# A change to a kernel

A Trainium2 kernel in Tile. Each change is traced through the code before it is run; then its result is given, and at the end why.

## The inputs

From the reference program:

~~~python
kernel_name = 'mk_cond_seq_d4_seqx_r4_2796f5'
~~~

The reference program's inputs, by name, type and shape:

~~~text
x: float32 [4, 512, 288]
cond_1152: float32 [4, 288]
L0_cond_w_adaln: float32 [288, 1728]
L0_cond_b_adaln: float32 [1728]
L0_cond_w_qkv: float32 [288, 864]
L0_cond_b_qkv: float32 [864]
L0_cond_w_proj: float32 [288, 288]
L0_cond_b_proj: float32 [288]
L0_cond_w_gate: float32 [288, 4]
L0_cond_w1: float32 [4, 288, 1152]
L0_cond_b1: float32 [4, 1152]
L0_cond_w2: float32 [4, 1152, 288]
L0_cond_b2: float32 [4, 288]
L1_cond_W_qkv: float32 [288, 864]
L1_cond_b_qkv: float32 [864]
L1_cond_W_proj: float32 [288, 288]
L1_cond_b_proj: float32 [288]
L1_cond_W_fc1: float32 [288, 1152]
L1_cond_b_fc1: float32 [1152]
L1_cond_W_fc2: float32 [1152, 288]
L1_cond_b_fc2: float32 [288]
L1_cond_W_ada: float32 [288, 1728]
L1_cond_b_ada: float32 [1728]
L2_cond_qkv_w: float32 [288, 864]
L2_cond_qkv_b: float32 [864]
L2_cond_proj_w: float32 [288, 288]
L2_cond_proj_b: float32 [288]
L2_cond_fc1_w: float32 [288, 1152]
L2_cond_fc1_b: float32 [1152]
L2_cond_fc2_w: float32 [1152, 288]
L2_cond_fc2_b: float32 [288]
L2_cond_ada_w: float32 [288, 1728]
L2_cond_ada_b: float32 [1728]
L3_cond_qkv_w: float32 [288, 864]
L3_cond_qkv_b: float32 [864]
L3_cond_out_w: float32 [288, 288]
L3_cond_out_b: float32 [288]
L3_cond_w1: float32 [288, 1152]
L3_cond_b1: float32 [1152]
L3_cond_w2: float32 [1152, 288]
L3_cond_b2: float32 [288]
L3_cond_ada_w: float32 [288, 1728]
L3_cond_ada_b: float32 [1728]
~~~

## The kernel

This version passes the check below.

~~~python
from contextlib import ExitStack
import numpy as np
import concourse.bass as bass
import concourse.tile as tile
from concourse import mybir
from concourse._compat import with_exitstack
from concourse.masks import make_identity
F32 = mybir.dt.float32
AF = mybir.ActivationFunctionType
ALU = mybir.AluOpType
AX = mybir.AxisListType
B, S, C = 4, 512, 288
NH, HD = 16, 18
NE = 4
FF = 4 * C
P = 128
KP = 96
NK = C // KP
HP = 32
HG = P // HP
NG = NH // HG
NT = B * S // P
TB = S // P
NF = FF // P
NL = 4
EPS = 1e-6
ONE = HD
SCALE = HD**-0.5
OVER_HEADS = 2
KF = 2
RC = C - KF * P
NR = 3
CX = KF * P + NR * RC
HO = HD + 1
LEAD = 6
N_UNITS = B * NG
N_STEPS = N_UNITS * TB
ATT_GAPS = 2 * (LEAD + N_STEPS + 1)
MLP_GAPS = 2 * NF
TRIOS = [[0, 1, 2], [3, 4, 5], [6, 7, 8]]
DUOS = [[0, 1], [2, 3], [4, 5], [6, 7], [8]]
@with_exitstack
def tile_dit_blocks(ctx: ExitStack, tc: tile.TileContext, x_in, cond_t, sel_den, sel_b, w_gate, layers, out):
    nc = tc.nc
    const = ctx.enter_context(tc.tile_pool(name="const", bufs=1))
    wpool = ctx.enter_context(tc.tile_pool(name="wpool", bufs=1))
    work = ctx.enter_context(tc.tile_pool(name="work", bufs=2))
    small = ctx.enter_context(tc.tile_pool(name="small", bufs=2))
    psum = ctx.enter_context(tc.tile_pool(name="psum", bufs=1, space=bass.MemoryType.PSUM))
    dram = ctx.enter_context(tc.tile_pool(name="dram", bufs=2, space=bass.MemoryType.DRAM))
    ctx.enter_context(tc.manual_schedule())
    banks = psum.tile([P, 8, 512], F32, name="banks")
    n_layers = len(layers)
    flow = {"now": 0, "turn": 0, "others": (6, 7), "stream": None, "credit": 0.0, "rate": 0.0, "next uses": False}
    ready = {}
    products, lanes, loads = [], [], []
    open_product, open_lane, open_load = [], [], []
    WAIT = "wait"
    BANK = "bank"
    def mark(key, delay=1):
        ready[key] = flow["now"] + delay
    def other():
        flow["turn"] += 1
        free = flow["others"]
        return banks[:, free[flow["turn"] % len(free)], :]
    def task(where, due, reads, gen):
        where.append((due, reads, gen))
        where.sort(key=lambda item: item[0])
    def take(where, late_only):
        for i, (due, reads, gen) in enumerate(where):
            if late_only and due > flow["now"]:
                return None
            if all(ready.get(key, 1 << 30) <= flow["now"] for key in reads):
                return where.pop(i)
        return None
    def fill(where, started, us):
        while True:
            if not started:
                item = take(where, us <= 0)
                if item is None:
                    return
                started.append(item)
            if us <= 0 and started[0][0] > flow["now"]:
                return
            try:
                took = next(started[0][2])
            except StopIteration:
                started.pop()
                continue
            if took is WAIT:
                return
            us -= took
    def gap(us):
        flow["now"] += 1
        used = flow["next uses"]
        before = flow["turn"]
        fill(products, open_product, 0.0 if used else us)
        used = used or flow["turn"] != before or bool(open_product)
        fill(lanes, open_lane, 0.5)
        fill(loads, open_load, 1000.0)
        if flow["stream"] is not None:
            flow["credit"] = min(flow["credit"] + flow["rate"], 2 * flow["rate"])
            close()
            while flow["credit"] > 0:
                cost = next(flow["stream"], None)
                flow["next uses"] = False
                if cost is None:
                    flow["stream"] = None
                    break
                if cost is BANK:
                    if used:
                        flow["next uses"] = True
                        break
                    used = True
                    continue
                flow["credit"] -= 1.0 if cost is WAIT else cost
    def rebase(start):
        for key in ready:
            ready[key] += start - flow["now"]
        flow["now"] = start
    def close():
        while open_product:
            if next(open_product[0][2], None) is None:
                open_product.pop()
    silu_c = const.tile([P, KF + 1, B], F32, name="silu_c")
    nc.sync.dma_start(silu_c[:, :KF, :], cond_t[: KF * P, :].rearrange("(k p) b -> p k b", p=P))
    nc.sync.dma_start(silu_c[:RC, KF, :], cond_t[KF * P :, :])
    selb = const.tile([P, B, P], F32, name="selb")
    x = const.tile([P, NT, C], F32, name="x")
    wg = const.tile([P, KF + 1, NE], F32, name="wg")
    ident = const.tile([P, P], F32, name="ident")
    make_identity(nc, ident)
    ones = const.tile([P, P], F32, name="ones")
    nc.gpsimd.memset(ones, 1.0)
    minus_half = const.tile([P, TB], F32, name="minus_half")
    nc.gpsimd.memset(minus_half, -0.5)
    mxs = [const.tile([P, TB, HG, HP], F32, name=f"mx{i}") for i in range(2)]
    for t in mxs:
        nc.gpsimd.memset(t, 0.0)
    nc.scalar.activation(silu_c[:, :KF], silu_c[:, :KF], AF.Silu)
    nc.scalar.activation(silu_c[:RC, KF], silu_c[:RC, KF], AF.Silu)
    w_att = {l: {} for l in range(n_layers)}
    def load_attention(l, parts=1):
        w, t = layers[l], w_att[l]
        wqk = wpool.tile([P, NK * 2 * NG * P], F32, tag="wqk", name=f"wqk{l}")
        if l == OVER_HEADS:
            t["wqkv"] = wqk[:, : NK * 3 * C].rearrange("p (k f) -> p k f", k=NK)
            nc.sync.dma_start(t["wqkv"][:KP], w["wqkv"].rearrange("(k p) f -> p k f", p=KP))
            nc.sync.dma_start(t["wqkv"][KP : KP + 1, NK - 1, :], w["bqkv"])
        else:
            wv = wpool.tile([P, NK, C], F32, tag="wv", name=f"wv{l}")
            t["wqk"] = wqk[:KP].rearrange("p (k s f) -> p k s f", k=NK, s=2)
            src = w["wqk"].rearrange("(k p) s f -> p k s f", p=KP)
            t["bqk"] = wpool.tile([P, 2, NG], F32, tag="bqk", name=f"bqk{l}")
            nc.sync.dma_start(t["bqk"], w["bqk"])
            if parts > 1:
                for s in range(2):
                    nc.sync.dma_start(t["wqk"][:, :, s, :P], src[:, :, s, :P])
            t["wv"] = wv[:KP]
            nc.sync.dma_start(t["wv"], w["wv"].rearrange("(k p) f -> p k f", p=KP))
            t["bv"] = wpool.tile([P, C], F32, tag="bv", name=f"bv{l}")
            nc.sync.dma_start(t["bv"], w["bv"].partition_broadcast(P))
            if parts > 1:
                for s in range(2):
                    nc.sync.dma_start(t["wqk"][:, :, s, P:], src[:, :, s, P:])
            else:
                nc.sync.dma_start(t["wqk"], src)
        mark(("loaded", l), 6)
        yield 0.0
    def load_projection(l):
        w, t = layers[l], w_att[l]
        wp = wpool.tile([P, NG, C], F32, tag="wp", name=f"wp{l}")
        t["wp"] = wp
        if l == OVER_HEADS:
            nc.sync.dma_start(wp[:KP, :NK, :], w["wp"].rearrange("(k p) f -> p k f", p=KP))
            nc.sync.dma_start(wp[KP : KP + 1, NK - 1, :], w["bp"])
        else:
            nc.sync.dma_start(wp, w["wp"].rearrange("(g p) f -> p g f", p=P))
        mark(("projection", l), 6)
        yield 0.0
    def scale_queries(l):
        nc.vector.tensor_scalar_mul(w_att[l]["bqk"][:, 0, :], w_att[l]["bqk"][:, 0, :], SCALE)
        mark(("weights", l))
        yield 0.2
    w_mlp = {}
    def load_mlp(l, e):
        w = layers[l]
        f = 3 * P
        t = w_mlp[l, e] = {"w1": [], "w2": []}
        for i in range(NF // 3):
            w1 = wpool.tile([P, KF * f + P], F32, tag="w1", bufs=4, name=f"w1_{l}_{e}_{i}")
            full = w1[:, : KF * f].rearrange("p (k f) -> p k f", k=KF)
            rest = w1[:, KF * f :]
            cols = slice(i * f, (i + 1) * f)
            nc.sync.dma_start(full, w["w1"][e, : KF * P, cols].rearrange("(k p) f -> p k f", p=P))
            for j in range(3):
                at = i * f + j * P
                nc.sync.dma_start(rest[j * RC : (j + 1) * RC, :], w["w1"][e, KF * P :, at : at + P])
            t["w1"].append((full, rest))
            w2 = wpool.tile([P, 3, C], F32, tag="w2", bufs=4, name=f"w2_{l}_{e}_{i}")
            nc.sync.dma_start(w2, w["w2"][e, cols, :].rearrange("(n p) c -> p n c", p=P))
            t["w2"].append(w2)
            if i == 0:
                t["b1"] = wpool.tile([P, NF], F32, tag="b1", bufs=2, name=f"b1_{l}_{e}")
                nc.sync.dma_start(t["b1"], w["b1"][e])
                t["b2"] = wpool.tile([P, C], F32, tag="b2", bufs=2, name=f"b2_{l}_{e}")
                for r in range(TB):
                    nc.sync.dma_start(t["b2"][r * HP : r * HP + 1, :], w["b2"][e : e + 1, :])
            yield 0.0
    mods, gates, rows_of, w_mod = {}, {}, {}, {}
    def load_modulation(l, half, kinds):
        w = layers[l]
        if kinds.start == 0:
            w_mod[l, half] = (
                wpool.tile([P, KF + 1, 3 * C], F32, tag="wada", name=f"wa_{l}_{half}"),
                wpool.tile([P, C], F32, tag="bada", name=f"bada_{l}_{half}"),
            )
        wa, bada = w_mod[l, half]
        at = slice(kinds.start * C, kinds.stop * C)
        src = slice((3 * half + kinds.start) * C, (3 * half + kinds.stop) * C)
        nc.sync.dma_start(wa[:, :KF, at], w["wada"][: KF * P, src].rearrange("(k p) f -> p k f", p=P))
        nc.sync.dma_start(wa[:RC, KF, at], w["wada"][KF * P :, src])
        for kind in kinds:
            src = slice((3 * half + kind) * C, (3 * half + kind + 1) * C)
            nc.sync.dma_start(bada[kind * HP : kind * HP + B, :], w["bada"][:, src].partition_broadcast(B))
        mark(("ada", l, half, kinds.stop), 6)
    def load_next_modulation(l, half):
        if half == 0:
            load_modulation(l, 1, range(3))
        elif l + 1 < n_layers:
            load_modulation(l + 1, 0, range(3))
    def mod_product(l, half, kinds):
        wa, bada = w_mod[l, half]
        if kinds.start == 0:
            rows_of[l, half] = small.tile([P, CX], F32, tag="row", name=f"row_{l}_{half}")
        row = rows_of[l, half]
        pr = other()
        for k in range(KF + 1):
            rows = slice(0, P if k < KF else RC)
            for kind in kinds:
                nc.tensor.matmul(
                    pr[kind * HP : kind * HP + B, :C], silu_c[rows, k, :],
                    wa[rows, k, kind * C : (kind + 1) * C], start=k == 0, stop=k == KF,
                )
        for kind in kinds:
            at = slice(kind * HP, kind * HP + B)
            nc.vector.tensor_tensor(row[at, :C], pr[at, :C], bada[at, :], ALU.add)
            if kind < 2 and half == 1:
                nc.gpsimd.tensor_copy(
                    row[at, C:].rearrange("p (r c) -> p r c", c=RC),
                    row[at, KF * P : C].unsqueeze(1).to_broadcast([B, NR - 1, RC]),
                )
        if kinds.stop == 3:
            mark(("gate row", l, half), 2)
            load_next_modulation(l, half)
    def modulation(l, half, kinds=range(3)):
        mod_product(l, half, kinds)
        yield 2.0
        if half == 0:
            parts = [(k * KP, KP) for k in range(NK)]
        else:
            parts = [(k * P, P) for k in range(KF)] + [(KF * P, NR * RC)]
        row = rows_of[l, half]
        mod = mods[l, half] = wpool.tile([P, 2, KF + 1, B], F32, tag=f"mod{half}", bufs=2, name=f"mod_{l}_{half}")
        if half == 0 and l == OVER_HEADS:
            nc.gpsimd.memset(mod[KP : KP + 1, 0], 0.0)
            nc.gpsimd.memset(mod[KP : KP + 1, 1], 1.0)
        yield 0.5
        for kind in range(2):
            at = slice(kind * HP, kind * HP + B)
            pt = other()
            for k, (c0, n) in enumerate(parts):
                nc.tensor.transpose(pt[:n, k * B : (k + 1) * B], row[at, c0 : c0 + n], ident[at, at])
            for k, (c0, n) in enumerate(parts):
                nc.vector.tensor_scalar_add(mod[:n, kind, k], pt[:n, k * B : (k + 1) * B], float(kind))
            yield 0.5
        mark(("mod", l, half))
    def gate_product(l, half):
        mod_product(l, half, range(2, 3))
        yield 1.5
    def gating(l, half):
        row = rows_of[l, half]
        gate = gates[l, half] = wpool.tile([P, B, C], F32, tag=f"gate{half}", name=f"gate_{l}_{half}")
        at = slice(2 * HP, 2 * HP + B)
        for b in range(B):
            pg = other()
            nc.tensor.matmul(pg[:, :C], selb[at, b, :], row[at, :C], start=True, stop=True)
            nc.scalar.copy(gate[:, b, :], pg[:, :C])
            yield 0.5
        mark(("gate", l, half))
    xh, ht = {}, {}
    held = []
    def norm(l, half, b):
        key = (l, half, b)
        n = f"{l}_{half}_{b}"
        mv = small.tile([P, TB, 2], F32, tag="mv", name=f"mv_{n}")
        for t in range(TB):
            st = small.tile([P, 6], F32, tag="st", bufs=4, name=f"st_{n}_{t}")
            nc.vector.bn_stats(st, x[:, b * TB + t, :])
            nc.vector.bn_aggr(mv[:, t, :], st)
            yield 0.6
        rstd = small.tile([P, TB], F32, tag="rstd", name=f"rstd_{n}")
        nc.vector.tensor_scalar_add(rstd, mv[:, :, 1], EPS)
        nc.gpsimd.tensor_tensor(rstd, rstd, minus_half, ALU.pow)
        while held:
            yield WAIT
        held.append(key)
        xh[key] = work.tile([P, TB, CX], F32, tag="xh", bufs=1, name=f"xh_{n}")
        yield 0.6
        for t in range(TB):
            nc.vector.tensor_scalar(
                xh[key][:, t, :C], x[:, b * TB + t, :], mv[:, t, 0:1], rstd[:, t : t + 1], ALU.subtract, ALU.mult
            )
            if t < TB - 1:
                yield 0.6
        if half == 1:
            nc.gpsimd.tensor_copy(
                xh[key][:, :, C:].rearrange("p t (r c) -> p t r c", c=RC),
                xh[key][:, :, KF * P : C].unsqueeze(2).to_broadcast([P, TB, NR - 1, RC]),
            )
        elif l == OVER_HEADS:
            nc.gpsimd.memset(xh[key][:, :, C : C + 1], 1.0)
        mark(("xh",) + key)
        yield 0.6
    def chunks(l, half, b):
        key = (l, half, b)
        mod = mods[l, half]
        if half == 0:
            ht[key] = work.tile([P, NK, S], F32, tag="ht", bufs=2, name=f"ht_{l}_{half}_{b}")
        else:
            ht[key] = work.tile([P, NK, S], F32, tag="hm", bufs=4, name=f"ht_{l}_{half}_{b}")
        for k in range(NK):
            if half == 0:
                at, n = k * KP, KP + (1 if l == OVER_HEADS and k == NK - 1 else 0)
            else:
                at, n = k * P, P if k < KF else CX - KF * P
            to = other()
            for t in range(TB):
                nc.tensor.transpose(to[:n, t * P : (t + 1) * P], xh[key][:, t, at : at + n], ident)
            nc.scalar.activation(
                ht[key][:n, k, :], to[:n, :], AF.Identity, bias=mod[:n, 0, k, b : b + 1],
                scale=mod[:n, 1, k, b : b + 1],
            )
            if k == NK - 1:
                held.remove(key)
                mark(("ht",) + key)
            yield 0.5
    def add_gated(t0, n, pp, gate, name, cw=None):
        b = t0 // TB
        upd = work.tile([P, 2, C], F32, tag="upd", bufs=2, name=f"upd_{name}")
        if cw is None:
            nc.vector.tensor_tensor(
                upd[:, :n, :], pp, gate[:, b : b + 1, :].to_broadcast([P, n, C]), ALU.mult
            )
        else:
            for j in range(n):
                nc.vector.scalar_tensor_tensor(
                    upd[:, j, :], pp[:, j, :], cw[:, t0 + j : t0 + j + 1], gate[:, b, :], ALU.mult, ALU.mult
                )
        nc.gpsimd.tensor_tensor(x[:, t0 : t0 + n, :], x[:, t0 : t0 + n, :], upd[:, :n, :], ALU.add)
    def heads(va):
        return va[:, :, : NH * HO].rearrange("p t (h d) -> p t h d", d=HO)
    def attention(l, start):
        w = w_att[l]
        PACE = (0.8, 2.0)
        qk, sums, done, ex, rec = {}, {}, {}, {}, {}
        ring = [0]
        WEIGHTS = banks[:, 3:5, :]
        SUMS = banks[:, 5, :]
        vas, counts = [], [0] * B
        def at_step(s):
            return start + 2 * (LEAD + s) + 1
        def constants():
            va = work.tile([P, TB, NH * HO + HP - HO], F32, tag="va", bufs=1, name=f"va_{l}")
            vas.append(va)
            nc.gpsimd.memset(va, 0.0)
            nc.gpsimd.memset(heads(va)[:, :, :, ONE : ONE + 1], 1.0)
            mark(("va", l))
            yield 0.5
        def count(b):
            counts[b] += 1
            if counts[b] == TB + NG:
                mark(("first products", l, b))
        def product(to, st, mv, us):
            for k in range(NK):
                nc.tensor.matmul(to, st(k), mv(k), start=k == 0, stop=k == NK - 1)
                if k < NK - 1:
                    yield us
        def values(b, t):
            pv = other()[:, :C]
            h = ht[l, 0, b]
            yield from product(pv, lambda k: h[:KP, k, t * P : (t + 1) * P], lambda k: w["wv"][:, k, :], 0.48)
            nc.vector.tensor_tensor(
                heads(vas[0])[:, t, :, :HD],
                pv.rearrange("p (h d) -> p h d", d=HD),
                w["bv"].rearrange("p (h d) -> p h d", d=HD),
                ALU.add,
            )
            count(b)
            yield 0.48
        def queries_keys(u):
            b, g = divmod(u, NG)
            h = ht[l, 0, b]
            t = work.tile([P, 2, S], F32, tag="qk", bufs=4, name=f"qk_{l}_{u}")
            for s in range(2):
                pq = other()
                yield from product(pq, lambda k: w["wqk"][:, k, s, g * P : (g + 1) * P], lambda k: h[:KP, k, :], 0.86)
                nc.scalar.activation(
                    t[:, s, :], pq, AF.Identity, bias=w["bqk"][:, s, g : g + 1], scale=1.0 if s else SCALE
                )
                if s == 0:
                    yield 0.86
            qk[u] = t
            count(b)
            yield 0.86
        def score(to, u, c, of, j):
            r = slice(j * HP, (j + 1) * HP)
            nc.tensor.matmul(to, qk[u][r, of, c * P : (c + 1) * P], qk[u][r, 1 - of, :], start=True, stop=True)
        def max_bank():
            ring[0] = (ring[0] + 1) % 3
            return banks[:, ring[0], :]
        def scores(step, half):
            maxima, weights = 0 <= step + LEAD < N_STEPS, 0 <= step < N_STEPS
            if maxima:
                mu, mc = divmod(step + LEAD, TB)
                pm = [max_bank() for _ in range(2)]
                for j in range(2):
                    score(pm[j], mu, mc, 0, 2 * half + j)
            if weights:
                wu, wc = divmod(step, TB)
                for j in range(2):
                    score(WEIGHTS[:, j, :], wu, wc, 1, 2 * (1 - half) + j)
                e = work.tile([P, 2, S], F32, tag="ex", bufs=4, name=f"ex_{l}_{step}_{half}")
                nc.scalar.activation(e, WEIGHTS, AF.Exp)
                ex[step, 1 - half] = e
                if half == 1 and wc == TB - 1:
                    mark(("qk free", l, wu), 0)
            if maxima:
                for j in range(2):
                    h = 2 * half + j
                    nc.vector.tensor_reduce(mxs[mu % 2][:, mc, h, ONE : ONE + 1], pm[j], AX.X, ALU.max)
                if half == 1 and mc == TB - 1:
                    mark(("maxima", l, mu))
        def set_maxima(u):
            pm = other()
            for c in range(TB):
                nc.tensor.transpose(
                    pm[:, c * P : (c + 1) * P], mxs[u % 2][:, c].rearrange("p j d -> p (j d)"), ident
                )
            nc.vector.tensor_tensor(qk[u][:, 0, :], pm, qk[u][:, 0, :], ALU.add)
            yield 0.5
        def sum_values(step):
            if not 0 <= step < N_STEPS:
                return
            u, c = divmod(step, TB)
            b, g = divmod(u, NG)
            for j in range(HG):
                at = (g * HG + j) * HO
                nc.tensor.matmul(
                    SUMS[j * HP : (j + 1) * HP, :], vas[0][:, c, at : at + HP], ex[step, j // 2][:, j % 2, :],
                    start=c == 0, stop=c == TB - 1,
                )
            if g == NG - 1:
                mark(("values free", l, b, c), 0)
            if c == TB - 1:
                done[u] = work.tile([P, S], F32, tag="ot", bufs=7, name=f"ot_{l}_{u}")
                nc.scalar.copy(done[u], SUMS)
                mark(("sums", l, u))
        def denominators(u):
            pd = other()
            for c in range(TB):
                nc.tensor.transpose(pd[:, c * P : (c + 1) * P], done[u][:, c * P : (c + 1) * P], ident)
            r1 = small.tile([P, TB, HG, 1], F32, tag="r1", name=f"r1_{l}_{u}")
            nc.vector.reciprocal(
                r1, pd.rearrange("p (c j d) -> p c j d", c=TB, j=HG)[:, :, :, ONE : ONE + 1]
            )
            rec[u] = work.tile([P, TB, HG, HP], F32, tag="rec", bufs=1, name=f"rec_{l}_{u}")
            nc.gpsimd.tensor_copy(rec[u], r1.to_broadcast([P, TB, HG, HP]))
            mark(("reciprocals", l, u), 2)
            yield 0.5
        def normalise(u):
            pd = other()
            for c in range(TB):
                nc.tensor.transpose(
                    pd[:, c * P : (c + 1) * P], rec[u][:, c].rearrange("p j d -> p (j d)"), ident
                )
            nc.vector.tensor_tensor(done[u], pd, done[u], ALU.mult)
            mark(("outputs", l, u))
            yield 0.5
        def project(b, t):
            pp = other()[:, :C]
            for g in range(NG):
                nc.tensor.matmul(
                    pp, done[b * NG + g][:, t * P : (t + 1) * P], w["wp"][:, g, :], start=g == 0, stop=g == NG - 1
                )
                if g < NG - 1:
                    yield 0.48
            add_gated(b * TB + t, 1, pp.unsqueeze(1), gates[l, 0], f"a_{l}_{b}_{t}")
            if t == TB - 1:
                mark(("x", l, 1, b))
            yield 0.48
        def steps():
            flow["others"] = (6, 7)
            for step in range(-LEAD, N_STEPS + 1):
                scores(step, 0)
                sum_values(step - 1)
                gap(PACE[0])
                scores(step, 1)
                gap(PACE[1])
            close()
        prev = l - 1
        idle = [] if l == 0 else [("over heads", prev)] if prev == OVER_HEADS else [("values free", prev, B - 1, TB - 1)]
        task(lanes, at_step(-LEAD) - 20, idle, constants())
        if l > 0:
            task(loads, at_step(-LEAD) - 20, [("first products", prev, B - 1)], load_attention(l))
            task(loads, at_step(-LEAD) - 20, [("x", prev, 1, B - 1)], load_projection(l))
        task(lanes, at_step(-LEAD) - 20, [("loaded", l)], scale_queries(l))
        for b in range(B):
            s0 = b * NG * TB
            last = s0 + NG * TB
            task(lanes, at_step(s0 - LEAD - 6), [("x", l, 0, b)], norm(l, 0, b))
            free = [("first products", l, b - 2)] if b >= 2 else []
            task(products, at_step(s0 - LEAD - 4), [("xh", l, 0, b), ("mod", l, 0)] + free, chunks(l, 0, b))
            for t in range(TB):
                free = ("va", l) if b == 0 else ("values free", l, b - 1, t)
                task(products, at_step(s0 + t - 1), [("ht", l, 0, b), ("weights", l), free], values(b, t))
                task(
                    products, at_step(last + 11 + t if b + 1 < B else last),
                    [("outputs", l, b * NG + g) for g in range(NG)] + [("gate", l, 0), ("projection", l)], project(b, t),
                )
            for g in range(NG):
                u, s = b * NG + g, s0 + g * TB
                free = [("qk free", l, u - 4)] if u >= 4 else idle
                task(products, at_step(s - LEAD - 1), [("ht", l, 0, b), ("weights", l)] + free, queries_keys(u))
                task(products, at_step(s + TB - LEAD + 1), [("maxima", l, u)], set_maxima(u))
                task(products, at_step(s + TB + 3), [("sums", l, u)], denominators(u))
                task(products, at_step(s + TB + 5), [("reciprocals", l, u)], normalise(u))
        return steps
    def attention_over_heads(l):
        w = w_att[l]
        GH = 4
        QUERIES = banks[:, 6, :]
        qkv, sc, pv, o, scratch, rt = {}, {}, {}, {}, {}, {}
        tiles = [(b, t) for b in range(B) for t in range(TB)]
        def kept(i, s):
            b, t = tiles[i]
            h = ht[l, 0, b]
            to = QUERIES[:, :C] if s == 0 else other()[:, :C]
            for k in range(NK):
                n = KP + (1 if k == NK - 1 else 0)
                nc.tensor.matmul(
                    to, h[:n, k, t * P : (t + 1) * P], w["wqkv"][:n, k, s * C : (s + 1) * C],
                    start=k == 0, stop=k == NK - 1,
                )
            if s == 1:
                qkv[i] = work.tile([P, 2, NH, HD], F32, tag="qk", bufs=4, name=f"kv_{l}_{i}")
            if s:
                nc.scalar.activation(
                    qkv[i][:, s - 1].rearrange("p h d -> p (h d)"), to, AF.Copy, scale=SCALE if s == 1 else 1.0
                )
        def weigh(i, g):
            hs = slice(g * GH, (g + 1) * GH)
            if g == 0:
                sc[i] = work.tile([P, NH, NH], F32, tag="hs", bufs=3, name=f"hs_{l}_{i}")
            prod = work.tile([P, GH, NH, HD], F32, tag="va", bufs=1, name=f"pq_{l}_{i}_{g}")
            nc.vector.tensor_tensor(
                prod,
                QUERIES[:, :C].rearrange("p (h d) -> p h d", d=HD)[:, hs, :].unsqueeze(2).to_broadcast([P, GH, NH, HD]),
                qkv[i][:, 0].unsqueeze(1).to_broadcast([P, GH, NH, HD]),
                ALU.mult,
            )
            nc.vector.tensor_reduce(sc[i][:, hs, :], prod, AX.X, ALU.add)
        def shift(i):
            top = small.tile([P, NH, 1], F32, tag="ht1", name=f"ht1_{l}_{i}")
            nc.vector.tensor_reduce(top, sc[i], AX.X, ALU.max)
            nc.vector.tensor_tensor(sc[i], sc[i], top.to_broadcast([P, NH, NH]), ALU.subtract)
        def weighted(i, g):
            hs = slice(g * GH, (g + 1) * GH)
            prod = work.tile([P, GH, HD, NH], F32, tag="ex", bufs=4, name=f"pv_{l}_{i}_{g}")
            nc.gpsimd.tensor_tensor(
                prod,
                sc[i][:, hs, :].unsqueeze(2).to_broadcast([P, GH, HD, NH]),
                qkv[i][:, 1].rearrange("p h d -> p d h").unsqueeze(1).to_broadcast([P, GH, HD, NH]),
                ALU.mult,
            )
            pv[i, g] = prod
        def summed(i, g):
            hs = slice(g * GH, (g + 1) * GH)
            if g == 0:
                o[i] = work.tile([P, NH, HD], F32, tag="ho", name=f"ho_{l}_{i}")
            nc.vector.tensor_reduce(o[i][:, hs, :], pv.pop((i, g)), AX.X, ALU.add)
        def finish(i):
            b, t = tiles[i]
            if t == 0:
                scratch[b] = dram.tile([NH, S, HD], F32, tag="scratch", name=f"scratch_{l}_{b}")
            den = small.tile([P, NH, 1], F32, tag="hd1", name=f"hd1_{l}_{i}")
            nc.vector.tensor_reduce(den, sc[i], AX.X, ALU.add)
            nc.vector.reciprocal(den, den)
            nc.gpsimd.tensor_tensor(o[i], o[i], den.to_broadcast([P, NH, HD]), ALU.mult)
            nc.sync.dma_start(scratch[b][:, t * P : (t + 1) * P, :].rearrange("h t d -> t h d"), o[i])
        def read(b):
            held.append(("rows", b))
            rows = work.tile([P, TB, CX], F32, tag="xh", bufs=1, name=f"rows_{l}_{b}")
            nc.sync.dma_start(
                rows[:, :, :C],
                scratch[b].rearrange("h t d -> (h t d)").rearrange("(n p c) -> p n c", p=P, c=C),
            )
            nc.gpsimd.memset(rows[:, :, C : C + 1], 1.0)
            xh["rows", b] = rows
        def turned(b, k):
            if k == 0:
                rt[b] = work.tile([P, NK, S], F32, tag="ht", bufs=2, name=f"rt_{l}_{b}")
            n = KP + (1 if k == NK - 1 else 0)
            to = other()
            for t in range(TB):
                nc.tensor.transpose(to[:n, t * P : (t + 1) * P], xh["rows", b][:, t, k * KP : k * KP + n], ident)
            nc.scalar.copy(rt[b][:n, k, :], to[:n, :])
            if k == NK - 1:
                held.remove(("rows", b))
        def project(b, t):
            pp = other()[:, :C]
            for k in range(NK):
                n = KP + (1 if k == NK - 1 else 0)
                nc.tensor.matmul(
                    pp, rt[b][:n, k, t * P : (t + 1) * P], w["wp"][:n, k, :], start=k == 0, stop=k == NK - 1
                )
            upd = work.tile([P, 2, C], F32, tag="upd", bufs=2, name=f"upd_a_{l}_{b}_{t}")
            nc.scalar.copy(upd[:, 0, :], pp)
            nc.gpsimd.tensor_tensor(upd[:, 0, :], upd[:, 0, :], gates[l, 0][:, b, :], ALU.mult)
            nc.gpsimd.tensor_tensor(x[:, b * TB + t, :], x[:, b * TB + t, :], upd[:, 0, :], ALU.add)
        def until(*keys):
            while any(ready.get(key, 1 << 30) > flow["now"] for key in keys):
                yield 1.0
        def normed(half, b):
            yield from until(("x", l, half, b))
            yield from norm(l, half, b)
        def turn_normed(half, b):
            yield from until(("mod", l, half), ("xh", l, half, b))
            yield BANK
            for _ in chunks(l, half, b):
                yield 0.1
                yield BANK
        def after(b):
            while held:
                yield 0.5
            read(b)
            yield 0.1
            yield 5.0
            yield from until(("gate", l, 0), ("projection", l))
            for k in range(NK):
                yield BANK
                turned(b, k)
                yield 0.1
            for t in range(TB):
                yield BANK
                project(b, t)
                yield 0.1
            mark(("x", l, 1, b), 0)
            yield from normed(1, b)
            yield from turn_normed(1, b)
        def stream():
            n = len(tiles)
            side = []
            def besides(k=1):
                for _ in range(k):
                    while side:
                        c = next(side[0], None)
                        if c is None:
                            side.pop(0)
                        else:
                            yield c
                            break
            yield from until(("loaded", l))
            yield from normed(0, 0)
            yield from turn_normed(0, 0)
            for s in (1, 2, 0):
                yield BANK
                kept(0, s)
                yield 0.3
            for i in range(n + 2):
                b, t = divmod(i, TB)
                if i < n and t == 1 and b + 1 < B:
                    side.append(normed(0, b + 1))
                if i < n and t == 3:
                    while side:
                        yield from besides()
                    if b + 1 < B:
                        yield from turn_normed(0, b + 1)
                    if b:
                        side.append(after(b - 1))
                for g in range(4):
                    if i < n:
                        weigh(i, g)
                        if g in (1, 2) and i + 1 < n:
                            yield BANK
                            kept(i + 1, g)
                        yield 2.8
                    yield from besides(3)
                if i < n:
                    shift(i)
                    if i + 1 < n:
                        kept(i + 1, 0)
                    else:
                        mark(("first products", l, B - 1), 2)
                    if i % 2:
                        for j in (i - 1, i):
                            nc.scalar.activation(sc[j], sc[j], AF.Exp)
                    yield 0.9
                for g in range(4):
                    if i >= 2:
                        summed(i - 2, g)
                    if 1 <= i <= n:
                        weighted(i - 1, g)
                    yield 1.4
                if i >= 2:
                    finish(i - 2)
                yield 0.7
            while side:
                yield from besides()
            mark(("over heads", l))
            yield from after(B - 1)
        return stream()
    lg = const.tile([P, NT, NE], F32, name="lg")
    cw = const.tile([P, NE, NT], F32, name="cw")
    def logits(l, b):
        pl = other()
        h = ht[l, 1, b]
        for t in range(TB):
            for k in range(KF + 1):
                rows = slice(0, P if k < KF else RC)
                nc.tensor.matmul(
                    pl[:, t * NE : (t + 1) * NE], h[rows, k, t * P : (t + 1) * P], wg[rows, k, :],
                    start=k == 0, stop=k == KF,
                )
        nc.vector.tensor_copy(lg[:, b * TB : (b + 1) * TB].rearrange("p t e -> p (t e)"), pl[:, : TB * NE])
        mark(("logits", l, b))
        yield 4.5
    def routing(l):
        rank = const.tile([P, NT, NE], F32, name="rank")
        for e in range(NE):
            nc.gpsimd.memset(rank[:, :, e : e + 1], float(e))
        for i in range(NE):
            for j in range(i + 1, NE):
                gt = small.tile([P, NT, 1], F32, tag="gt", name=f"gt_{l}_{i}_{j}")
                nc.vector.tensor_tensor(gt, lg[:, :, j : j + 1], lg[:, :, i : i + 1], ALU.is_gt)
                nc.vector.tensor_tensor(rank[:, :, i : i + 1], rank[:, :, i : i + 1], gt, ALU.add)
                nc.vector.tensor_tensor(rank[:, :, j : j + 1], rank[:, :, j : j + 1], gt, ALU.subtract)
        top = const.tile([P, NT, 1], F32, name="top")
        nc.vector.tensor_reduce(top, lg, AX.X, ALU.max)
        nc.vector.tensor_tensor(lg, lg, top.to_broadcast([P, NT, NE]), ALU.subtract)
        nc.scalar.activation(lg, lg, AF.Exp)
        nc.vector.tensor_single_scalar(rank, rank, 1.5, ALU.is_lt)
        nc.vector.tensor_tensor(lg, lg, rank, ALU.mult)
        nc.vector.tensor_reduce(top, lg, AX.X, ALU.add)
        nc.vector.reciprocal(top, top)
        nc.vector.tensor_tensor(
            cw.rearrange("p e t -> p t e"), lg, top.to_broadcast([P, NT, NE]), ALU.mult
        )
        mark(("routing", l))
        yield 0.6
    pending_down = []
    def mlp(l, e, b, groups, experts=False, last=True, hook=None):
        h, w, gate = ht[l, 1, b], w_mlp[l, e], gates[l, 1]
        func = AF.Gelu if l == 2 else AF.Gelu_apprx_tanh
        US = 0.5
        def up(fs):
            for j, f in enumerate(fs):
                full = w["w1"][f // 3][0]
                for k in range(KF):
                    nc.tensor.matmul(
                        banks[:, 4 + j, :], full[:, k, (f % 3) * P : (f % 3 + 1) * P], h[:, k, :],
                        start=k == 0, stop=False,
                    )
                gap(US)
            hid = []
            for j, f in enumerate(fs):
                r = slice((f % 3) * RC, (f % 3 + 1) * RC)
                nc.tensor.matmul(banks[:, 4 + j, :], w["w1"][f // 3][1][r, :], h[r, KF, :], start=False, stop=True)
            for j, f in enumerate(fs):
                t = work.tile([P, S], F32, tag="ot", bufs=7, name=f"hid_{l}_{e}_{b}_{f}")
                nc.scalar.activation(t, banks[:, 4 + j, :], func, bias=w["b1"][:, f : f + 1])
                hid.append(t)
            return hid
        def down(fs, hid):
            if fs[0] == 0:
                for t in range(TB):
                    r = slice(t * HP, t * HP + 1)
                    nc.tensor.matmul(banks[:, t, :C], ones[r, :], w["b2"][r, :], start=True, stop=False)
            for f, hf in zip(fs, hid):
                for t in range(TB):
                    nc.tensor.matmul(
                        banks[:, t, :C], hf[:, t * P : (t + 1) * P], w["w2"][f // 3][:, f % 3, :],
                        start=False, stop=f == NF - 1,
                    )
                if f < NF - 1:
                    gap(US)
            if hook is not None and fs[-1] % 3 == 2:
                hook(fs[-1] // 3)
            if fs[-1] == NF - 1:
                for i in range(TB // 2):
                    t0 = b * TB + 2 * i
                    add_gated(
                        t0, 2, banks[:, 2 * i : 2 * i + 2, :C], gate, f"m_{l}_{e}_{b}_{i}",
                        cw[:, e, :] if experts else None,
                    )
                    if l == n_layers - 1:
                        nc.sync.dma_start(
                            out[t0 * P : (t0 + 2) * P, :].rearrange("(t p) c -> p t c", p=P), x[:, t0 : t0 + 2, :]
                        )
                if last:
                    mark(("x", l + 1, 0, b))
                gap(US)
        for fs in groups:
            hid = up(fs)
            if pending_down:
                pending_down.pop()()
            pending_down.append(lambda fs=fs, hid=hid: down(fs, hid))
    starts, pos = {}, 200
    for l in range(n_layers):
        if l != OVER_HEADS:
            starts["attention", l] = pos
            pos += ATT_GAPS
        starts["mlp", l] = pos
        pos += MLP_GAPS * B * (NE if l == 0 else 1)
    load_modulation(0, 0, range(2))
    for b in range(B):
        nc.sync.dma_start(
            x[:, b * TB : (b + 1) * TB, :], x_in[b * S : (b + 1) * S, :].rearrange("(t p) c -> p t c", p=P)
        )
        mark(("x", 0, 0, b), 0)
        if b == 0:
            list(load_attention(0, parts=2))
            nc.sync.dma_start(selb[2 * HP : 2 * HP + B], sel_b)
            load_modulation(0, 0, range(2, 3))
    list(load_projection(0))
    nc.sync.dma_start(wg[:, :KF, :], w_gate[: KF * P, :].rearrange("(k p) e -> p k e", p=P))
    nc.sync.dma_start(wg[:RC, KF, :], w_gate[KF * P :, :])
    list(load_mlp(0, 0))
    steps = {}
    for l in range(n_layers):
        if l == OVER_HEADS:
            base = starts["mlp", l - 1]
            first = base + 4
        else:
            base = starts["attention", l]
            first = base - 60 if l else -100
            steps[l] = attention(l, base)
        if l == 0:
            task(products, -100, [], modulation(l, 0, range(2)))
            task(products, base, [("mod", l, 0)], gate_product(l, 0))
        else:
            task(products, first, [("ada", l, 0, 3), ("gate", l - 1, 0)], modulation(l, 0))
        before = [("x", l - 1, 1, B - 1)] if l else []
        task(products, base + 20, [("gate row", l, 0)] + before, gating(l, 0))
        before = [("gate", l - 1, 1)] if l else []
        task(products, base + 40, [("ada", l, 1, 3)] + before, modulation(l, 1))
        before = [("mlp", l - 1)] if l else []
        task(products, base + 60, [("gate row", l, 1)] + before, gating(l, 1))
        if l == OVER_HEADS:
            task(loads, base, [("first products", l - 1, B - 1)], load_attention(l))
            task(loads, base, [("x", l - 1, 1, B - 1)], load_projection(l))
            continue
        for b in range(B):
            due = base + 2 * (LEAD + (b + 1) * NG * TB + 24)
            task(lanes, due, [("x", l, 1, b)], norm(l, 1, b))
            task(products, due + 4, [("xh", l, 1, b), ("mod", l, 1)], chunks(l, 1, b))
            if l == 0:
                task(products, due + 8, [("ht", l, 1, b)], logits(l, b))
        if l == 0:
            task(lanes, starts["mlp", 0] + 12, [("logits", 0, b) for b in range(B)], routing(0))
        else:
            task(loads, base, [("mlp", l - 1)], load_mlp(l, 0))
    flow["now"] = -1
    while ready.get(("ht", 0, 0, 0), 1 << 30) > flow["now"]:
        gap(0.5)
    rebase(starts["attention", 0] - 12)
    for _ in range(12):
        gap(1.0)
    def lead_attention(l):
        rebase(starts["attention", l])
        steps[l]()
        assert flow["now"] == starts["mlp", l]
        flow["others"] = (7,)
    def flush(l):
        while pending_down:
            pending_down.pop()()
        close()
        mark(("mlp", l), 0)
    def loader(l, e):
        tiles = load_mlp(l, e)
        next(tiles)
        return lambda i: next(tiles, None)
    lead_attention(0)
    for e in range(NE):
        for b in range(B):
            hook = loader(0, e + 1) if e + 1 < NE and b == B - 1 else None
            mlp(0, e, b, TRIOS, True, e == NE - 1, hook)
    flush(0)
    lead_attention(1)
    flow["stream"], flow["rate"] = attention_over_heads(OVER_HEADS), 4.0
    for b in range(B):
        mlp(1, 0, b, DUOS, hook=loader(2, 0) if b == B - 1 else None)
    flush(1)
    flow["rate"] = 5.0
    for b in range(B):
        while ready.get(("ht", 2, 1, b), 1 << 30) > flow["now"]:
            gap(0.5)
        mlp(2, 0, b, DUOS)
    flush(2)
    lead_attention(3)
    for b in range(B):
        mlp(3, 0, b, TRIOS)
    flush(3)
    assert not products and not lanes and not loads, (products, lanes, loads)
_NAMES = [
    dict(qkv="L0_cond_{}_qkv", proj="L0_cond_{}_proj", ada="L0_cond_{}_adaln", fc1="L0_cond_{}1", fc2="L0_cond_{}2"),
    dict(qkv="L1_cond_{W}_qkv", proj="L1_cond_{W}_proj", ada="L1_cond_{W}_ada", fc1="L1_cond_{W}_fc1", fc2="L1_cond_{W}_fc2"),
    dict(qkv="L2_cond_qkv_{}", proj="L2_cond_proj_{}", ada="L2_cond_ada_{}", fc1="L2_cond_fc1_{}", fc2="L2_cond_fc2_{}"),
    dict(qkv="L3_cond_qkv_{}", proj="L3_cond_out_{}", ada="L3_cond_ada_{}", fc1="L3_cond_{}1", fc2="L3_cond_{}2"),
]
def _lay_out(inputs):
    def get(l, part, which):
        pattern = _NAMES[l][part]
        if "{W}" in pattern:
            return np.asarray(inputs[pattern.replace("{W}", "W" if which == "w" else "b")])
        return np.asarray(inputs[pattern.format(which)])
    arrays = {
        "x": np.asarray(inputs["x"]).reshape(B * S, C),
        "cond_t": np.asarray(inputs["cond_1152"]).T,
        "w_gate": np.asarray(inputs["L0_cond_w_gate"]),
    }
    sel_den = np.zeros((HG, HP, HG, HP), np.float32)
    sel_b = np.zeros((B, B, P), np.float32)
    for j in range(HG):
        sel_den[j, ONE, j, :] = 1.0
    for b in range(B):
        sel_b[b, b, :] = 1.0
    arrays["sel_den"] = sel_den.reshape(P, P)
    arrays["sel_b"] = sel_b
    for l in range(NL):
        w, bias = get(l, "qkv", "w"), get(l, "qkv", "b")
        e = NE if l == 0 else 1
        arrays.update({
            f"{l}_wada": get(l, "ada", "w"),
            f"{l}_bada": get(l, "ada", "b").reshape(1, 6 * C),
            f"{l}_w1": get(l, "fc1", "w").reshape(e, C, FF),
            f"{l}_b1": get(l, "fc1", "b").reshape(e, NF, P).transpose(0, 2, 1),
            f"{l}_w2": get(l, "fc2", "w").reshape(e, FF, C),
            f"{l}_b2": get(l, "fc2", "b").reshape(e, C),
        })
        if l == OVER_HEADS:
            arrays.update({
                f"{l}_wqkv": w,
                f"{l}_bqkv": bias.reshape(1, 3 * C),
                f"{l}_wp": get(l, "proj", "w"),
                f"{l}_bp": get(l, "proj", "b").reshape(1, C),
            })
            continue
        wqk = np.zeros((C, 2, NH, HP), np.float32)
        wqk[..., :HD] = w[:, : 2 * C].reshape(C, 2, NH, HD)
        bqk = np.zeros((2, NH, HP), np.float32)
        bqk[..., :HD] = bias[: 2 * C].reshape(2, NH, HD)
        bqk[1, :, ONE] = -1.0
        wp = np.zeros((NH, HP, C), np.float32)
        wp[:, :HD, :] = get(l, "proj", "w").reshape(NH, HD, C)
        wp[0, ONE, :] = get(l, "proj", "b")
        arrays.update({
            f"{l}_wqk": wqk.reshape(C, 2, NH * HP),
            f"{l}_bqk": bqk.reshape(2, NG, P).transpose(2, 0, 1),
            f"{l}_wv": w[:, 2 * C :],
            f"{l}_bv": bias[2 * C :].reshape(1, C),
            f"{l}_wp": wp.reshape(NH * HP, C),
        })
    return {k: np.ascontiguousarray(v) for k, v in arrays.items()}
def _build(tc, nc, ins, out, n_layers=NL):
    layers = [
        {k.removeprefix(f"{l}_"): ap for k, ap in ins.items() if k.startswith(f"{l}_")} for l in range(n_layers)
    ]
    tile_dit_blocks(
        tc, ins["x"], ins["cond_t"], ins["sel_den"], ins["sel_b"], ins["w_gate"], layers, out
    )
def kernel(**inputs):
    import concourse.bacc as bacc
    from concourse.bass_utils import run_bass_kernel_spmd
    nc = bacc.Bacc("TRN2", target_bir_lowering=False, num_devices=1)
    laid = _lay_out(inputs)
    ins = {
        k: nc.dram_tensor(f"in_{k}", v.shape, mybir.dt.from_np(v.dtype), kind="ExternalInput").ap()
        for k, v in laid.items()
    }
    out = nc.dram_tensor("out_x", (B * S, C), F32, kind="ExternalOutput").ap()
    with tile.TileContext(nc) as tc:
        _build(tc, nc, ins, out)
    r = run_bass_kernel_spmd(nc, [{f"in_{k}": v for k, v in laid.items()}], core_ids=[0])
    return r.results[0]["out_x"].reshape(B, S, C)
~~~

## The check

Each version is built for the chip and then run in the instruction-level simulator with its race detector on. The run must end, and the outputs must be finite and agree with the reference within bounds. A version can fail by a data race, a semaphore race, a deadlock, NaN or inf, wrong values, a read of memory that it has not written, or a refusal by the build. The simulator fills memory that was never written with NaN and refuses most reads of bytes that still belong to an earlier tile. Tile gives a tile its slot at its first write; tiles of one tag take their slots in the order in which the code first writes them, while other ready work may be reordered; a deadlock over slots is found when the kernel is built.

## Change 1, to the kernel above

~~~diff
--- before.py
+++ after.py
@@ -200,10 +200,10 @@
             w2 = wpool.tile([P, 3, C], F32, tag="w2", bufs=4, name=f"w2_{l}_{e}_{i}")
             nc.sync.dma_start(w2, w["w2"][e, cols, :].rearrange("(n p) c -> p n c", p=P))
             t["w2"].append(w2)
-            if i == 0:
+            if i == 1:
                 t["b1"] = wpool.tile([P, NF], F32, tag="b1", bufs=2, name=f"b1_{l}_{e}")
                 nc.sync.dma_start(t["b1"], w["b1"][e])
-                t["b2"] = wpool.tile([P, C], F32, tag="b2", bufs=2, name=f"b2_{l}_{e}")
+                t["b2"] = wpool.tile([P, C], F32, tag="b2", bufs=1, name=f"b2_{l}_{e}")
                 for r in range(TB):
                     nc.sync.dma_start(t["b2"][r * HP : r * HP + 1, :], w["b2"][e : e + 1, :])
             yield 0.0
@@ -246,7 +246,7 @@
             at = slice(kind * HP, kind * HP + B)
             nc.vector.tensor_tensor(row[at, :C], pr[at, :C], bada[at, :], ALU.add)
             if kind < 2 and half == 1:
-                nc.gpsimd.tensor_copy(
+                nc.vector.tensor_copy(
                     row[at, C:].rearrange("p (r c) -> p r c", c=RC),
                     row[at, KF * P : C].unsqueeze(1).to_broadcast([B, NR - 1, RC]),
                 )
@@ -293,7 +293,7 @@
     def norm(l, half, b):
         key = (l, half, b)
         n = f"{l}_{half}_{b}"
-        mv = small.tile([P, TB, 2], F32, tag="mv", name=f"mv_{n}")
+        mv = small.tile([P, TB, 2], F32, tag="mv", bufs=1, name=f"mv_{n}")
         for t in range(TB):
             st = small.tile([P, 6], F32, tag="st", bufs=4, name=f"st_{n}_{t}")
             nc.vector.bn_stats(st, x[:, b * TB + t, :])
@@ -474,7 +474,7 @@
             nc.vector.reciprocal(
                 r1, pd.rearrange("p (c j d) -> p c j d", c=TB, j=HG)[:, :, :, ONE : ONE + 1]
             )
-            rec[u] = work.tile([P, TB, HG, HP], F32, tag="rec", bufs=1, name=f"rec_{l}_{u}")
+            rec[u] = work.tile([P, TB, HG, HP], F32, tag="rows", bufs=1, name=f"rec_{l}_{u}")
             nc.gpsimd.tensor_copy(rec[u], r1.to_broadcast([P, TB, HG, HP]))
             mark(("reciprocals", l, u), 2)
             yield 0.5
@@ -587,7 +587,7 @@
         def summed(i, g):
             hs = slice(g * GH, (g + 1) * GH)
             if g == 0:
-                o[i] = work.tile([P, NH, HD], F32, tag="ho", name=f"ho_{l}_{i}")
+                o[i] = work.tile([P, NH, HD], F32, tag="ho", bufs=1, name=f"ho_{l}_{i}")
             nc.vector.tensor_reduce(o[i][:, hs, :], pv.pop((i, g)), AX.X, ALU.add)
         def finish(i):
             b, t = tiles[i]
@@ -599,8 +599,7 @@
             nc.gpsimd.tensor_tensor(o[i], o[i], den.to_broadcast([P, NH, HD]), ALU.mult)
             nc.sync.dma_start(scratch[b][:, t * P : (t + 1) * P, :].rearrange("h t d -> t h d"), o[i])
         def read(b):
-            held.append(("rows", b))
-            rows = work.tile([P, TB, CX], F32, tag="xh", bufs=1, name=f"rows_{l}_{b}")
+            rows = work.tile([P, TB, C + 1], F32, tag="rows", bufs=1, name=f"rows_{l}_{b}")
             nc.sync.dma_start(
                 rows[:, :, :C],
                 scratch[b].rearrange("h t d -> (h t d)").rearrange("(n p c) -> p n c", p=P, c=C),
@@ -615,8 +614,6 @@
             for t in range(TB):
                 nc.tensor.transpose(to[:n, t * P : (t + 1) * P], xh["rows", b][:, t, k * KP : k * KP + n], ident)
             nc.scalar.copy(rt[b][:n, k, :], to[:n, :])
-            if k == NK - 1:
-                held.remove(("rows", b))
         def project(b, t):
             pp = other()[:, :C]
             for k in range(NK):
@@ -641,11 +638,6 @@
                 yield 0.1
                 yield BANK
         def after(b):
-            while held:
-                yield 0.5
-            read(b)
-            yield 0.1
-            yield 5.0
             yield from until(("gate", l, 0), ("projection", l))
             for k in range(NK):
                 yield BANK
@@ -688,6 +680,8 @@
                         yield from turn_normed(0, b + 1)
                     if b:
                         side.append(after(b - 1))
+                if t == 2 and b:
+                    read(b - 1)
                 for g in range(4):
                     if i < n:
                         weigh(i, g)
@@ -718,6 +712,7 @@
             while side:
                 yield from besides()
             mark(("over heads", l))
+            read(B - 1)
             yield from after(B - 1)
         return stream()
     lg = const.tile([P, NT, NE], F32, name="lg")
@@ -736,7 +731,7 @@
         mark(("logits", l, b))
         yield 4.5
     def routing(l):
-        rank = const.tile([P, NT, NE], F32, name="rank")
+        rank = work.tile([P, NT, NE], F32, tag="hs", bufs=3, name="rank")
         for e in range(NE):
             nc.gpsimd.memset(rank[:, :, e : e + 1], float(e))
         for i in range(NE):
@@ -745,7 +740,7 @@
                 nc.vector.tensor_tensor(gt, lg[:, :, j : j + 1], lg[:, :, i : i + 1], ALU.is_gt)
                 nc.vector.tensor_tensor(rank[:, :, i : i + 1], rank[:, :, i : i + 1], gt, ALU.add)
                 nc.vector.tensor_tensor(rank[:, :, j : j + 1], rank[:, :, j : j + 1], gt, ALU.subtract)
-        top = const.tile([P, NT, 1], F32, name="top")
+        top = small.tile([P, NT, 1], F32, tag="gt", name="top")
         nc.vector.tensor_reduce(top, lg, AX.X, ALU.max)
         nc.vector.tensor_tensor(lg, lg, top.to_broadcast([P, NT, NE]), ALU.subtract)
         nc.scalar.activation(lg, lg, AF.Exp)
~~~

### Trace

1. Hunks in order.
 - `load_mlp`: b1/b2 load at `i == 1`; tag b2 goes to 1 slot.
 - `mod_product`: row copy moves from gpsimd to vector.
 - `norm`: tag mv in `small` goes from 2 slots to 1.
 - `denominators`: rec moves to tag rows.
 - `summed`: tag ho goes to 1 slot.
 - `read`: rows leaves tag xh for tag rows, width C+1 = 289, and no longer enters `held`.
 - `turned`: `held.remove` goes.
 - `after`: the `held` wait, `read` and the 5.0 yield go.
 - `stream`: `read(b - 1)` at t == 2, `read(B - 1)` at the end.
 - `routing`: rank moves to tag hs, top to tag gt.

2. b1/b2: is either used before its load? `loader` runs only i = 0. TRIOS calls the hook in the downs of groups 0, 1 and 2, so i = 1 runs in down(0) of b = 3, before the next expert's first `up`. DUOS has fs[-1] = 1,3,5,7,8, and the hook fires at 5 and 8; i = 1 runs at 5. Layers 1 and 3 drain the generator whole. The b2 read sits under `fs[0] == 0`, before the hook in that same batch, so one slot suffices. b1 keeps two slots for the later `up` calls.

3. Row copy: SBUF to SBUF, 4 partitions starting at 0 or 32, legal on VectorE. It follows the add into `row` in program order, and Tile tracks the dependency.

4. Space per partition. Added: rows 4·289·4 = 4624, padded to 4640, against rec 2048, so +2592. Removed: b2 1152, ho 1152, mv 32, rank 256, top 64 = 2656. Net is -64 bytes. hs slots are 1024 bytes against rank's 256; gt slots are 64 against top's 64.

5. rows: is scratch complete at each read? `finish(i - 2)` for tile 4b-1 runs at i = 4b+1, and `read(b - 1)` at i = 4b+2. `read(3)` comes after i = 17, which finishes tile 15. Readers `turned(b-1, 0..2)` start at i = 4b+3 and end within a few side slots, before i = 4b+6 writes the next rows. `turned` for k = 2 reads columns 192..288, all written (memset of column 288). rec(1,15) is consumed near the start of mlp(1), long before `read(0)` at i = 6; layer 3's rec follows rows(3). These accesses are ordered.

6. ho: `summed(i-2, 0)` and `finish(i-2)` both fall in trip i; the next tile starts in trip i+1. No overlap. rank and top live inside one uninterrupted piece of `routing`.

7. mv: can two norms be open together? mv is written by `bn_aggr(mv[:, t, :], st)` and last read by `mv[:, t, 0:1]` in the final `tensor_scalar`, about nine yields later. Norms run from two places: `lanes` (`fill(lanes, open_lane, 0.5)`, one yield per gap unless overdue) and the layer 2 stream (`normed`). `held` does not help: mv is written before `while held`. Within the stream, `side[0]` is exhausted before the next, so stream norms are sequential. The pairs to test are lane against stream.

8. First meeting: norm(1,1,3) against stream norm(2,0,0). Counting gaps from the start of mlp(1), unit 15 is normalised near gap 2 and projected near gap 4, so the lane norm runs about 5..14. x(2,0,0) is marked after 17 + 2 gaps, so the stream norm starts near 20. No overlap.

9. Layer 3 lane norms. x(3,0,b) is marked in the last down of mlp(2,0,b), which stays in `pending_down` until mlp(2,0,b+1) has made its first `up` (2 gaps). That needs ht(2,1,b+1). So norm(3,0,0) comes after norm(2,1,1) and may meet norm(2,1,2); norm(3,0,1) may meet norm(2,1,3).
 Running the stream's credits by hand gives i = 7 near gap 67, ht(2,1,0) near 88, ht(2,1,1) near 118. norm(3,0,0) then runs about 121..129, and norm(2,1,2) starts only in trip i = 16, near 132. They miss.

10. Let T be the gap where ht(2,1,2) is ready, near 141. mlp(2,0,1) began near 118 and takes 18 gaps, so mlp(2,0,2) starts at about T. Two gaps of `up([0,1])` later, x(3,0,1) is marked, and lane norm(3,0,1) starts at about T+4. Its due is at_step(16-12) = start+21, with attention 3 starting at 144, so 165. It is not overdue, hence one yield per gap: bn passes T+4..T+7, rstd at T+8, the `tensor_scalar` reads of mv to about T+12.
 On the stream, T falls at the end of trip i = 17 or in `while side`. Then come `read(B - 1)` and `after(B - 1)`. Its gate and projection waits are met; three `turned` and four `project` calls each take a BANK, with `others` = (7,), one per gap. norm(2,1,3) therefore starts at about T+8 or T+9, since x(2,1,3) is marked with delay 0.

11. So the emitted order is: writes of mv for 3_0_1, then bn_aggr into mv for 2_1_3, then `tensor_scalar` reading mv of 3_0_1. With two slots both tiles fit. With one slot the first write of mv_2_1_3 must wait for the release of mv_3_0_1, whose last reader stands later on the same VectorE queue. The Trainium skill page on PSUM describes that queue as strict FIFO, and `tc.manual_schedule()` is taken to keep the written order. The wait can never be met. Could the overlap vanish by estimate error? The lane norm is open about nine gaps and the stream norm starts near their middle; about four gaps of error, or T past roughly 160 making the lane norm overdue, would be needed.

12. tag ht, two slots: rt[3] is first written near T+2, before chunks(3,0,1) can be. rt[2] and ht(3,0,0) use the slots of dead layer 2 tiles. This closes.

13. Weighing: the other reduced tags have disjoint lifetimes, and the moved reads follow their writers. The single mv slot is the one fault found: two interleaved norms near the end of layer 2's stream put a slot request ahead of the reads that free it. The forecast is a slot deadlock found at build; the residual doubt is the hand count of gaps.

Verdict before the run: it deadlocks (chance of passing: 23 in 100).

### Result

The version deadlocked.

~~~text
DeadlockException: Deadlock detected!
Tile mv_2_1_3_8512 (needed by I-8515, InstBNStatsAggregate from kernel.py::300) is waiting for a slot of tag 'mv' of pool 'small' (bufs=1); all of that tag's slots are held by mv_3_0_1_8440.
Tile w1_3_0_1_8843 (needed by I-8844, InstDMACopy from kernel.py::195) is waiting for a slot of tag 'w1' of pool 'wpool' (bufs=4); all of that tag's slots are held by w1_2_0_0_7124, w1_2_0_1_7367, w1_2_0_2_7413, w1_3_0_0_8836.
If the tiles on a line above must be live at the same time, raise bufs= for their tag or give some of them another tag.
  line 987, in kernel: with tile.TileContext(nc) as tc:
~~~

## Trying a fix

Steps 7 to 11 found this fault: `mv_2_1_3` waits for the one slot of tag mv, held by `mv_3_0_1`, exactly the pair named there. The w1 line likely follows from it, since layer 2's matmuls still hold `w1_2_0_0`. Two norms open together need two mv slots.

~~~diff
--- before.py
+++ after.py
@@ -294,5 +294,5 @@
         key = (l, half, b)
         n = f"{l}_{half}_{b}"
-        mv = small.tile([P, TB, 2], F32, tag="mv", bufs=1, name=f"mv_{n}")
+        mv = small.tile([P, TB, 2], F32, tag="mv", bufs=2, name=f"mv_{n}")
         for t in range(TB):
             st = small.tile([P, 6], F32, tag="st", bufs=4, name=f"st_{n}_{t}")
~~~

With two slots, `mv_2_1_3` is written while the last reads of `mv_3_0_1` are still to come, as in the passing kernel. At most one lane norm and one stream norm are open at once, so two suffice. The slot costs 32 bytes against a saving of 64, so space still fits. The remaining risk is a fault hidden behind the stall, in the shared rows tag or the single b2 slot; their readers all precede the next write in the code. Chance of passing: 90 in 100.

The patched version passed the check.

The run confirms that a second mv slot removes the deadlock, and the `w1` line went with it, as the try held likely; the patched version was not run on a chip. The patch cures the fault with no added order and gives up the change's 32 bytes for that slot. The other hunks passed only together, so none is proven alone.

## Why change 1 failed

A tile needs a free slot of its tag at its first write, and a slot is freed only after the last use of the tile in it; the check's text gives the first half, and the message shows the slot still held. The emitted order puts the first `bn_aggr` into `mv_2_1_3` ahead of the last reads of `mv_3_0_1` on the same VectorE queue, so with one slot the write waits for reads that stand behind it. Before the change, the pool's `bufs=2` left room for one norm from each of the two sources, lane and stream. `held` gave no protection, since it is tested only after the `bn_aggr` writes.

On a chip. The build stops while the instructions are being ordered, so no program exists and nothing reaches a chip.

The trace in hindsight. The forecast was right, and by the real cause. Steps 7, 10 and 11 decided it and hold. The gap counts in steps 9 and 10 were hand estimates, and step 11 took it as given that `tc.manual_schedule()` keeps the written order; the result bears out the overlap and its direction. The patched version's pass settles for the check, with the hunks taken together, the doubts over tags rows, ho, b2, hs and gt.

To carry over. When a tag inside a helper generator loses a slot, count the drivers that can have that generator open at once against the slots that remain, and check whether any guard such as `held` comes before the tile's first write rather than after it.
